# A change to a kernel

A Trainium2 kernel in raw Bass. Each change is traced through the code before it is run; then its result is given, and at the end why.

## The inputs

From the reference program:

~~~python
kernel_name = 'mk_vit_tower_postln_d1_tok_img256_r4_776b69'
~~~

The reference program's inputs, by name, type and shape:

~~~text
x: float32 [16, 3, 96, 96]
L0_tok_W: float32 [64, 768]
L0_tok_b: float32 [64]
L0_attn_Wq: float32 [64, 64]
L0_attn_Wk: float32 [64, 64]
L0_attn_Wv: float32 [64, 64]
L0_ffn_gate_w: float32 [64, 16]
L0_ffn_gate_b: float32 [16]
L0_ffn_w1: float32 [16, 64, 128]
L0_ffn_b1: float32 [16, 128]
L0_ffn_w2: float32 [16, 128, 64]
L0_ffn_b2: float32 [16, 64]
L0_ffn_gamma: float32 [64]
L0_ffn_beta: float32 [64]
~~~

## The kernel

This version passes the check below.

~~~python
from contextlib import ExitStack
import concourse.bass as bass
from concourse import mybir
F32 = mybir.dt.float32
BF16 = mybir.dt.bfloat16
U32 = mybir.dt.uint32
ALU = mybir.AluOpType
ACT = mybir.ActivationFunctionType
AX_X = mybir.AxisListType.X
PATCH = 16
TOPK = 2
EPS = 1e-5
MASKED = -1.0e10
OTHER_IMAGE = -1.0e30
FAR = 4096.0
TABLES = "natural_log_exp_and_others"
WARM = 8
def vit_tower(nc: bass.Bass, x_kt, tokw, small, w1, w2b1, out):
    P, HALVES, CH, HT = x_kt.shape
    D = small.shape[0]
    PAIRS, F = w1.shape[1], w1.shape[2]
    E = 2 * PAIRS
    N = out.shape[1]
    TT = 2 * N
    NT = HT // TT
    SCALE = float(D) ** -0.5
    RING = 2
    assert P == 2 * D == F and NT * TT == HT and out.shape[0] * N == HALVES * HT and CH % 2 == 0
    with ExitStack() as ctx:
        def sb(name, shape, dt=F32):
            return ctx.enter_context(nc.sbuf_tensor(name, shape, dt))
        def sem(name):
            return ctx.enter_context(nc.semaphore(name))
        def bc(ap, shape):
            return ap.to_broadcast(shape)
        xk = sb("xk", [P, HALVES, CH, HT])
        tokwb_sb = sb("tokwb_sb", [P, CH * D + 1])
        tokw_sb = tokwb_sb[:, 0:CH * D].rearrange("p (c d) -> p c d", c=CH)
        tok_b = tokwb_sb[:, CH * D:CH * D + 1]
        small_sb = sb("small_sb", [D, small.shape[1]])
        w1_sb = sb("w1_sb", [P, PAIRS, F])
        w2b1_sb = sb("w2b1_sb", [F, E * D + E])
        w2_sb = w2b1_sb[:, 0:E * D].rearrange("f (e d) -> f e d", e=E)
        b1_sb = w2b1_sb[:, E * D:E * D + E]
        wq, wk, wv = (small_sb[:, D * k:D * (k + 1)] for k in range(3))
        o = 3 * D
        b2 = small_sb[0:E, o:o + D]
        o += D
        gate_w = small_sb[:, o:o + E]
        o += E
        gamma, beta = (small_sb[:, o + k:o + k + 1] for k in range(2))
        gate_b = small_sb[0:E, o + 2:o + 3]
        steps = sb("steps", [1, P])
        minus = sb("minus", [1, P])
        minus2 = sb("minus2", [1, P])
        ones = sb("ones", [1, P])
        first = sb("first", [1, TT])
        second = sb("second", [1, TT])
        first_far = sb("first_far", [1, TT])
        second_far = sb("second_far", [1, TT])
        ident = sb("ident", [TT, TT])
        cen2 = sb("cen2", [P, D])
        mask = sb("mask", [TT, TT])
        other = sb("other", [TT, TT])
        iota_e = sb("iota_e", [TT, E])
        eps_t = sb("eps_t", [TT, 1])
        eps_row = sb("eps_row", [1, 8])
        bwarm = sb("bwarm", [P, 8])
        zeros = sb("zeros", [P, 512], BF16)
        gcen = sb("gcen", [D, D])
        a2 = sb("a2", [P, 2, D])
        wv2 = sb("wv2", [P, D])
        cgc2 = sb("cgc2", [P, D])
        betac = sb("betac", [TT, D])
        hT = sb("hT", [P, HALVES, HT])
        tT = sb("tT", [P, HALVES, HT])
        nsmax = sb("nsmax", [TT, HALVES, NT])
        e_sb = sb("e_sb", [TT, HALVES, NT, TT])
        ssum = sb("ssum", [TT, HALVES, NT])
        srec = sb("srec", [TT, HALVES, NT])
        vs = sb("vs", [TT, HALVES, NT, D])
        sq = sb("sq", [TT, HALVES, 3, NT, D])
        var = sb("var", [TT, HALVES, 3, NT])
        lnv = sb("lnv", [TT, HALVES, 3, NT])
        rstd = sb("rstd", [TT, HALVES, 3, NT])
        y1d = sb("y1d", [TT, HALVES, NT, 2, D])
        yb = sb("yb", [TT, HALVES, NT, D])
        y1T = sb("y1T", [P, HALVES, HT])
        lg = sb("lg", [TT, HALVES, NT, E])
        top = sb("top", [TT, HALVES, NT, 8])
        topi = sb("topi", [TT, HALVES, NT, 8], U32)
        gd = sb("gd", [TT, HALVES, NT])
        gw = sb("gw", [TT, HALVES, NT, TOPK])
        gden = sb("gden", [TT, HALVES, NT])
        hot = sb("hot", [TT, HALVES, NT, TOPK, E])
        g = sb("g", [TT, HALVES, NT, E])
        gT = sb("gT", [E, HALVES, HT])
        grow = sb("grow", [1, HALVES, E * HT])
        gb = sb("gb", [P, HALVES, E, HT])
        hid = sb("hid", [F, HALVES, E, HT])
        moe = sb("moe", [P, HALVES, HT])
        y3 = sb("y3", [TT, HALVES, NT, D])
        fin = sb("fin", [TT, HALVES, NT, D])
        banks = ctx.enter_context(nc.psum_tensor("banks", [P, 8, 512], F32))
        def tiles(bank, width):
            return banks[0:TT, bank, 0:NT * width].rearrange("p (t d) -> p t d", t=NT)
        p_h = [banks[:, b, 0:HT] for b in (0, 4)]
        p_t = [banks[:, b, 0:HT] for b in (1, 5)]
        p_s = [tiles(b, TT) for b in (2, 6)]
        p_v = [tiles(b, D) for b in (3, 7)]
        p_y = [tiles(b, D) for b in (0, 4)]
        p_yT = [banks[:, b, 0:HT] for b in (1, 5)]
        p_lg = [tiles(b, E) for b in (2, 6)]
        p_gT = banks[0:E, 7, 0:HT]
        p_hid = banks[:, 0:4, 0:HT]
        p_moe = [banks[:, b, 0:HT] for b in (5, 6)]
        p_c = [tiles(b, D) for b in (4, 5)]
        p_cg = [tiles(b, D) for b in (7, 4)]
        p_a, p_wv, p_cgc = banks[:, 5, 0:D], banks[:, 6, 0:D], banks[:, 7, 0:D]
        p_beta = banks[0:TT, 7, D:2 * D]
        p_apart, p_iota = banks[0:TT, 6, D:D + TT], banks[0:TT, 6, D + TT:D + TT + E]
        p_apart2 = banks[:, 6, D + TT + E:2 * D + TT + E]
        X_PARTS = tuple((c, c + 2) for c in range(0, CH, 2))
        x_in = [[sem(f"x_in{h}{c}") for c in range(len(X_PARTS))] for h in range(HALVES)]
        tokw_in, small_in, w1_in, w2_in = (sem(n) for n in ("tokw_in", "small_in", "w1_in", "w2_in"))
        eps_row_ready, bwarm_ready, zeros_ready, eps_ready = (
            sem(n) for n in ("eps_row_ready", "bwarm_ready", "zeros_ready", "eps_ready"))
        steps_ready, rows_ready, apart_psum, other_ready = (
            sem(n) for n in ("steps_ready", "rows_ready", "apart_psum", "other_ready"))
        cen_ready, ident_ready, iota_ready, below_ready, mask_ready, gcen_ready = (
            sem(n) for n in ("cen_ready", "ident_ready", "iota_ready", "below_ready", "mask_ready", "gcen_ready"))
        a_psum, wv_psum, late_psum = sem("a_psum"), sem("wv_psum"), sem("late_psum")
        a_ready, wv_ready, late_ready = sem("a_ready"), sem("wv_ready"), sem("late_ready")
        h_psum, h_ready, t_psum, t_ready = sem("h_psum"), sem("h_ready"), sem("t_psum"), sem("t_ready")
        s_psum, smax_ready, e_ready, srec_ready = sem("s_psum"), sem("smax_ready"), sem("e_ready"), sem("srec_ready")
        v_psum, vs_ready, y_psum = sem("v_psum"), sem("vs_ready"), sem("y_psum")
        sq_ready = [sem(f"sq_ready{k}") for k in range(3)]
        var_ready = [sem(f"var_ready{k}") for k in range(3)]
        ln_ready = [sem(f"ln_ready{k}") for k in range(3)]
        rstd_ready = [sem(f"rstd_ready{k}") for k in range(3)]
        y1_ready, yb_ready, yT_psum, yT_ready = sem("y1_ready"), sem("yb_ready"), sem("yT_psum"), sem("yT_ready")
        lg_psum, lg_ready, top_ready, topi_ready = sem("lg_psum"), sem("lg_ready"), sem("top_ready"), sem("topi_ready")
        gd_ready, ge_ready, gden_ready, gw0_ready, gw_ready = (
            sem(n) for n in ("gd_ready", "ge_ready", "gden_ready", "gw0_ready", "gw_ready"))
        hot_ready, hotw_ready, g_ready, gT_psum, gT_ready = (
            sem(n) for n in ("hot_ready", "hotw_ready", "g_ready", "gT_psum", "gT_ready"))
        grow_in = [sem(f"grow_in{h}") for h in range(HALVES)]
        gb_ready = sem("gb_ready")
        hid_psum, hid_relu, hid_ready = sem("hid_psum"), sem("hid_relu"), sem("hid_ready")
        moe_psum, moe_ready, c_psum, cg_psum = sem("moe_psum"), sem("moe_ready"), sem("c_psum"), sem("cg_psum")
        y3_ready, fin_ready, out_done = sem("y3_ready"), sem("fin_ready"), sem("out_done")
        BCASTS = (0, 2, 4, 8, 12, E)
        out_v = out.rearrange("b n d -> (b n) d").rearrange("(h t p) d -> h p t d", h=HALVES, t=NT)
        block = ctx.enter_context(nc.Block())
        @block.sync
        def _(sp):
            sp.dma_start(tokwb_sb[:, :], tokw).then_inc(tokw_in, 16)
            for h in range(HALVES):
                for j, (c0, c1) in enumerate(X_PARTS):
                    sp.dma_start(xk[:, h, c0:c1, :], x_kt[:, h, c0:c1, :]).then_inc(x_in[h][j], 16)
            sp.dma_start(w1_sb[:, :, :], w1).then_inc(w1_in, 16)
            sp.dma_start(w2b1_sb[:, :], w2b1).then_inc(w2_in, 16)
            for h in range(HALVES):
                sp.wait_ge(gT_ready, h + 1)
                sp.dma_start(grow[0:1, h, :].rearrange("o (e n) -> o e n", e=E),
                             gT[:, h, :]).then_inc(grow_in[h], 16)
            for h in range(HALVES):
                sp.wait_ge(fin_ready, h + 1)
                sp.dma_start(out_v[h], fin[:, h, :, :]).then_inc(out_done, 16)
            sp.wait_ge(out_done, 16 * HALVES)
        @block.gpsimd
        def _(pool):
            nc.gpsimd.memset(eps_row[:, :], EPS).then_inc(eps_row_ready, 1)
            pool.wait_ge(eps_row_ready, 1)
            nc.gpsimd.partition_broadcast(bwarm[:, :], eps_row[0:1, :], P).then_inc(bwarm_ready, 1)
            for h in range(HALVES):
                pool.wait_ge(grow_in[h], 16)
                for e0, e1 in zip(BCASTS, BCASTS[1:]):
                    nc.gpsimd.partition_broadcast(
                        gb[:, h, e0:e1, :].rearrange("p e n -> p (e n)"),
                        grow[0:1, h, HT * e0:HT * e1], P).then_inc(gb_ready, e1 - e0)
        @block.scalar
        def _(act):
            def tokens(h):
                act.wait_ge(h_psum, h + 1)
                nc.scalar.activation(hT[:, h, :], p_h[h], ACT.Identity, bias=tok_b).then_inc(h_ready, 1)
            def exps(h):
                act.wait_ge(smax_ready, h + 1)
                for t in range(NT):
                    nc.scalar.activation(e_sb[:, h, t, :], p_s[h][:, t, :], ACT.Exp, bias=nsmax[:, h, t:t + 1],
                                         accum_out=ssum[:, h, t:t + 1]).then_inc(e_ready, 1)
            def squares(h, k, src):
                nc.scalar.activation(sq[:, h, k, :, :], src, ACT.Square, scale=D ** -0.5).then_inc(sq_ready[k], 1)
            def inverse_deviation(h, k):
                act.wait_ge(var_ready[k], h + 1)
                nc.scalar.activation(lnv[:, h, k, :], var[:, h, k, :], ACT.Ln, bias=eps_t[:, :]).then_inc(ln_ready[k], 1)
                act.wait_ge(ln_ready[k], h + 1)
                nc.scalar.activation(rstd[:, h, k, :], lnv[:, h, k, :], ACT.Exp, scale=-0.5).then_inc(rstd_ready[k], 1)
            def yT_copy(h):
                act.wait_ge(yT_psum, h + 1)
                nc.scalar.copy(y1T[:, h, :], p_yT[h]).then_inc(yT_ready, 1)
            def lg_copy(h):
                act.wait_ge(lg_psum, h + 1)
                nc.scalar.copy(lg[:, h, :, :], p_lg[h]).then_inc(lg_ready, 1)
            def gate_exp(h):
                act.wait_ge(gd_ready, h + 1)
                nc.scalar.activation(gw[:, h, :, 1], gd[:, h, :], ACT.Exp).then_inc(ge_ready, 1)
            def gT_copy(h):
                act.wait_ge(gT_psum, h + 1)
                nc.scalar.copy(gT[:, h, :], p_gT).then_inc(gT_ready, 1)
            def relu(h, e):
                act.wait_ge(hid_psum, h * PAIRS + e // 2 + 1)
                nc.scalar.activation(hid[:, h, e, :], p_hid[:, e % 4, :], ACT.Relu,
                                     bias=b1_sb[:, e:e + 1]).then_inc(hid_relu, 1)
            def moe_copy(h):
                act.wait_ge(moe_psum, h + 1)
                nc.scalar.copy(moe[D:P, h, :], p_moe[h][D:P, :]).then_inc(moe_ready, 1)
            def norm1(h):
                act.wait_ge(y_psum, h + 1)
                squares(h, 0, p_y[h])
                inverse_deviation(h, 0)
            def norm2(h):
                act.wait_ge(c_psum, h + 1)
                squares(h, 1, p_c[h])
                inverse_deviation(h, 1)
            def norm3(h):
                act.wait_ge(y3_ready, h + 1)
                squares(h, 2, y3[:, h, :, :])
                inverse_deviation(h, 2)
            act.dma_start(small_sb[:, :], small).then_inc(small_in, 16)
            nc.scalar.preload_act_table_set(TABLES)
            act.wait_ge(a_psum, 1)
            nc.scalar.activation(a2[:, :, :], bc(p_a.unsqueeze(1), [P, 2, D]), ACT.Copy, scale=SCALE).then_inc(a_ready, 1)
            act.wait_ge(tokw_in, 16)
            tokens(0)
            exps(0)
            tokens(1)
            act.wait_ge(eps_ready, 1)
            norm1(0)
            yT_copy(0)
            lg_copy(0)
            exps(1)
            gate_exp(0)
            act.wait_ge(w2_in, 16)
            relu(0, 0)
            relu(0, 1)
            norm1(1)
            relu(0, 2)
            relu(0, 3)
            yT_copy(1)
            gT_copy(0)
            relu(0, 4)
            relu(0, 5)
            lg_copy(1)
            relu(0, 6)
            relu(0, 7)
            gate_exp(1)
            for e in range(8, E):
                relu(0, e)
                if e == 11:
                    gT_copy(1)
            for e in range(E):
                relu(1, e)
            moe_copy(0)
            norm2(0)
            norm3(0)
            moe_copy(1)
            norm2(1)
            norm3(1)
        @block.vector
        def _(dve):
            def t_copy(h):
                dve.wait_ge(t_psum, h + 1)
                nc.vector.tensor_copy(tT[:, h, :], p_t[h]).then_inc(t_ready, 1)
            def softmax_max(h):
                dve.wait_ge(s_psum, h + 1)
                nc.vector.tensor_reduce(nsmax[:, h, :], p_s[h], AX_X, ALU.max, negate=True).then_inc(smax_ready, 1)
            def values(h):
                dve.wait_ge(e_ready, NT * (h + 1))
                nc.vector.reciprocal(srec[:, h, :], ssum[:, h, :]).then_inc(srec_ready, 1)
                dve.wait_ge(srec_ready, h + 1)
                dve.wait_ge(v_psum, h + 1)
                nc.vector.tensor_tensor(vs[:, h, :, :], p_v[h], bc(srec[:, h, :].unsqueeze(2), [TT, NT, D]),
                                        ALU.mult).then_inc(vs_ready, 1)
            def variance(h, k):
                dve.wait_ge(sq_ready[k], h + 1)
                nc.vector.tensor_reduce(var[:, h, k, :], sq[:, h, k, :, :], AX_X, ALU.add).then_inc(var_ready[k], 1)
            def norm1_out(h):
                dve.wait_ge(rstd_ready[0], h + 1)
                shape = [TT, NT, 2, D]
                nc.vector.tensor_tensor(y1d[:, h, :, :, :], bc(p_y[h].unsqueeze(2), shape),
                                        bc(rstd[:, h, 0, :].unsqueeze(2).unsqueeze(3), shape),
                                        ALU.mult).then_inc(y1_ready, 1)
            def y1_beta(h):
                dve.wait_ge(y1_ready, h + 1)
                nc.vector.tensor_tensor(yb[:, h, :, :], y1d[:, h, :, 0, :], bc(betac[:, :].unsqueeze(1), [TT, NT, D]),
                                        ALU.add).then_inc(yb_ready, 1)
            def gates_top(h):
                dve.wait_ge(lg_ready, h + 1)
                for t in range(NT):
                    nc.vector.max(top[:, h, t, :], lg[:, h, t, :]).then_inc(top_ready, 1)
                dve.wait_ge(top_ready, NT * (h + 1))
                nc.vector.tensor_tensor(gd[:, h, :], top[:, h, :, 1], top[:, h, :, 0], ALU.subtract).then_inc(gd_ready, 1)
                for t in range(NT):
                    nc.vector.max_index(topi[:, h, t, :], top[:, h, t, :], lg[:, h, t, :]).then_inc(topi_ready, 1)
            def gates_out(h):
                shape = [TT, NT, TOPK, E]
                dve.wait_ge(ge_ready, h + 1)
                nc.vector.tensor_scalar(gden[:, h, :], gw[:, h, :, 1], 1.0, None, ALU.add).then_inc(gden_ready, 1)
                dve.wait_ge(topi_ready, NT * (h + 1))
                nc.vector.tensor_tensor(hot[:, h, :, :, :], bc(iota_e[:, :].unsqueeze(1).unsqueeze(1), shape),
                                        bc(topi[:, h, :, 0:TOPK].unsqueeze(3), shape),
                                        ALU.is_equal).then_inc(hot_ready, 1)
                dve.wait_ge(gden_ready, h + 1)
                nc.vector.reciprocal(gw[:, h, :, 0], gden[:, h, :]).then_inc(gw0_ready, 1)
                dve.wait_ge(gw0_ready, h + 1)
                nc.vector.tensor_tensor(gw[:, h, :, 1], gw[:, h, :, 1], gw[:, h, :, 0], ALU.mult).then_inc(gw_ready, 1)
                dve.wait_ge(gw_ready, h + 1)
                dve.wait_ge(hot_ready, h + 1)
                nc.vector.tensor_tensor(hot[:, h, :, :, :], hot[:, h, :, :, :],
                                        bc(gw[:, h, :, :].unsqueeze(3), shape), ALU.mult).then_inc(hotw_ready, 1)
                dve.wait_ge(hotw_ready, h + 1)
                nc.vector.tensor_tensor(g[:, h, :, :], hot[:, h, :, 0, :], hot[:, h, :, 1, :],
                                        ALU.add).then_inc(g_ready, 1)
            def gate_hidden(h, e):
                dve.wait_ge(hid_relu, h * E + e + 1)
                dve.wait_ge(gb_ready, h * E + e + 1)
                nc.vector.tensor_tensor(hid[:, h, e, :], hid[:, h, e, :], gb[:, h, e, :], ALU.mult).then_inc(hid_ready, 1)
            def norm2_out(h):
                dve.wait_ge(rstd_ready[1], h + 1)
                dve.wait_ge(cg_psum, h + 1)
                dve.wait_ge(yb_ready, h + 1)
                for t in range(NT):
                    ins = nc.vector.scalar_tensor_tensor(out=y3[:, h, t, :], in0=p_cg[h][:, t, :],
                                                         scalar=rstd[:, h, 1, t:t + 1], in1=yb[:, h, t, :],
                                                         op0=ALU.mult, op1=ALU.add)
                ins.then_inc(y3_ready, 1)
            def norm3_out(h):
                dve.wait_ge(rstd_ready[2], h + 1)
                nc.vector.tensor_tensor(fin[:, h, :, :], y3[:, h, :, :],
                                        bc(rstd[:, h, 2, :].unsqueeze(2), [TT, NT, D]), ALU.mult).then_inc(fin_ready, 1)
            def moe_add(h):
                dve.wait_ge(moe_psum, h + 1)
                nc.vector.tensor_tensor(moe[0:D, h, :], p_moe[h][0:D, :], y1T[0:D, h, :], ALU.add).then_inc(moe_ready, 1)
            nc.vector.memset(zeros[:, :], 0.0).then_inc(zeros_ready, 1)
            nc.vector.memset(steps[:, 0:1], 0.0).then_inc(steps_ready, 1)
            nc.vector.memset(ones[:, :], 1.0).then_inc(rows_ready, 1)
            nc.vector.memset(first[:, 0:N], 1.0).then_inc(rows_ready, 1)
            nc.vector.memset(first[:, N:TT], 0.0).then_inc(rows_ready, 1)
            nc.vector.memset(second[:, 0:N], 0.0).then_inc(rows_ready, 1)
            nc.vector.memset(second[:, N:TT], 1.0).then_inc(rows_ready, 1)
            nc.vector.memset(first_far[:, 0:N], FAR).then_inc(rows_ready, 1)
            nc.vector.memset(first_far[:, N:TT], 0.0).then_inc(rows_ready, 1)
            nc.vector.memset(second_far[:, 0:N], 0.0).then_inc(rows_ready, 1)
            nc.vector.memset(second_far[:, N:TT], FAR).then_inc(rows_ready, 1)
            nc.vector.memset(eps_t[:, :], EPS).then_inc(eps_ready, 1)
            for k in range(7):
                n = 1 << k
                dve.wait_ge(steps_ready, k + 1)
                nc.vector.tensor_scalar(steps[:, n:2 * n], steps[:, 0:n], float(n), None, ALU.add).then_inc(steps_ready, 1)
            dve.wait_ge(steps_ready, 8)
            nc.vector.tensor_scalar(minus[:, :], steps[:, :], -1.0, None, ALU.mult).then_inc(rows_ready, 1)
            nc.vector.tensor_scalar(minus2[:, :].rearrange("o (a d) -> o a d", a=2),
                                    bc(steps[:, 0:D].unsqueeze(1), [1, 2, D]), -1.0, None,
                                    ALU.mult).then_inc(rows_ready, 1)
            dve.wait_ge(apart_psum, 1)
            nc.vector.tensor_scalar(cen2[:, :], p_apart2, 0.0, -1.0 / D, ALU.is_equal, ALU.add).then_inc(cen_ready, 1)
            nc.vector.tensor_scalar(ident[:, :], p_apart, 0.0, None, ALU.is_equal).then_inc(ident_ready, 1)
            nc.vector.tensor_scalar(other[:, :], p_apart, FAR / 2, OTHER_IMAGE, ALU.is_ge, ALU.mult).then_inc(other_ready, 1)
            nc.vector.tensor_scalar(mask[:, :], p_apart, 0.0, MASKED * SCALE, ALU.is_ge, ALU.mult).then_inc(below_ready, 1)
            nc.vector.tensor_copy(iota_e[:, :], p_iota).then_inc(iota_ready, 1)
            dve.wait_ge(other_ready, 1)
            dve.wait_ge(below_ready, 1)
            nc.vector.tensor_tensor(mask[:, :], mask[:, :], other[:, :], ALU.add).then_inc(mask_ready, 1)
            dve.wait_ge(small_in, 16)
            dve.wait_ge(cen_ready, 1)
            nc.vector.tensor_scalar(gcen[:, :], cen2[0:D, :], gamma, None, ALU.mult).then_inc(gcen_ready, 1)
            dve.wait_ge(wv_psum, 1)
            nc.vector.tensor_copy(wv2[:, :], p_wv).then_inc(wv_ready, 1)
            t_copy(0)
            softmax_max(0)
            values(0)
            dve.wait_ge(late_psum, 1)
            nc.vector.tensor_copy(cgc2[:, :], p_cgc).then_inc(late_ready, 1)
            nc.vector.tensor_copy(betac[:, :], p_beta).then_inc(late_ready, 1)
            t_copy(1)
            variance(0, 0)
            softmax_max(1)
            norm1_out(0)
            dve.wait_ge(iota_ready, 1)
            gates_top(0)
            values(1)
            gates_out(0)
            variance(1, 0)
            norm1_out(1)
            dve.wait_ge(late_ready, 2)
            y1_beta(0)
            gates_top(1)
            gates_out(1)
            y1_beta(1)
            for e in range(E):
                gate_hidden(0, e)
            for e in range(E):
                gate_hidden(1, e)
                if e == 3:
                    moe_add(0)
                if e == 5:
                    variance(0, 1)
                if e == 7:
                    norm2_out(0)
                if e == 9:
                    variance(0, 2)
                if e == 11:
                    norm3_out(0)
            moe_add(1)
            variance(1, 1)
            norm2_out(1)
            variance(1, 2)
            norm3_out(1)
        @block.tensor
        def _(pe):
            def embed(h, j):
                pe.wait_ge(x_in[h][j], 16)
                for c in range(*X_PARTS[j]):
                    half = slice(D * (c % 2), D * (c % 2 + 1))
                    mm = nc.tensor.matmul(p_h[h][half, :], tokw_sb[:, c, :], xk[:, h, c, :],
                                          start=(c < 2), stop=(c >= CH - 2))
                if j == len(X_PARTS) - 1:
                    mm.then_inc(h_psum, 1)
            def mask_scores(h):
                nc.tensor.matmul(p_s[h], ident[:, :], bc(mask[:, :].unsqueeze(1), [TT, NT, TT]),
                                 start=True, stop=False, skip_group_check=True)
            def project(h):
                pe.wait_ge(h_ready, h + 1)
                nc.tensor.matmul(p_t[h], a2[:, :, :].rearrange("p a d -> p (a d)"), hT[:, h, :],
                                 start=True, stop=True).then_inc(t_psum, 1)
            def scores(h):
                pe.wait_ge(t_ready, h + 1)
                for t in range(NT):
                    cols = slice(TT * t, TT * (t + 1))
                    mm = nc.tensor.matmul(p_s[h][:, t, :], hT[:, h, cols], tT[:, h, cols],
                                          start=False, stop=True, skip_group_check=True)
                mm.then_inc(s_psum, 1)
            def value_rows(h):
                for t in range(NT):
                    mm = nc.tensor.matmul(p_v[h][:, t, :], hT[:, h, TT * t:TT * (t + 1)], wv2[:, :],
                                          start=True, stop=True)
                mm.then_inc(v_psum, 1)
            def residual(h):
                for t in range(NT):
                    nc.tensor.matmul(p_y[h][:, t, :], hT[:, h, TT * t:TT * (t + 1)], cen2[:, :],
                                     start=(t == 0), stop=False, skip_group_check=True)
            def attend(h):
                pe.wait_ge(vs_ready, h + 1)
                for t in range(NT):
                    mm = nc.tensor.matmul(p_y[h][:, t, :], e_sb[:, h, t, :], vs[:, h, t, :],
                                          start=False, stop=True, skip_group_check=True)
                mm.then_inc(y_psum, 1)
            def y1_transpose(h):
                pe.wait_ge(y1_ready, h + 1)
                for t in range(NT):
                    mm = nc.tensor.transpose(p_yT[h][:, TT * t:TT * (t + 1)],
                                             y1d[:, h, t, :, :].rearrange("p a d -> p (a d)"), ident[:, :])
                mm.then_inc(yT_psum, 1)
            def logits(h):
                nc.tensor.matmul(p_lg[h], bc(gate_b, [E, TT]), bc(ident[0:E, 0:E].unsqueeze(1), [E, NT, E]),
                                 start=True, stop=False, skip_group_check=True)
                pe.wait_ge(yT_ready, h + 1)
                for t in range(NT):
                    mm = nc.tensor.matmul(p_lg[h][:, t, :], y1T[0:D, h, TT * t:TT * (t + 1)], gate_w,
                                          start=False, stop=True, skip_group_check=True)
                mm.then_inc(lg_psum, 1)
            def gates_transpose(h):
                pe.wait_ge(g_ready, h + 1)
                if h:
                    pe.wait_ge(gT_ready, h)
                for t in range(NT):
                    mm = nc.tensor.transpose(p_gT[:, TT * t:TT * (t + 1)], g[:, h, t, :], ident[:, :])
                mm.then_inc(gT_psum, 1)
            def experts_in(h, p):
                i = h * PAIRS + p
                if i >= RING:
                    pe.wait_ge(hid_relu, 2 * (i - RING + 1))
                for r in range(2):
                    rows = slice(D * r, D * (r + 1))
                    mm = nc.tensor.matmul(p_hid[:, (2 * p + r) % 4, :], w1_sb[rows, p, :], y1T[rows, h, :],
                                          start=True, stop=True)
                mm.then_inc(hid_psum, 1)
            def experts_out(h, p):
                pe.wait_ge(hid_ready, h * E + 2 * p + 2)
                for r in range(2):
                    e = 2 * p + r
                    mm = nc.tensor.matmul(p_moe[h][D * r:D * (r + 1), :], w2_sb[:, e, :], hid[:, h, e, :],
                                          start=(p == 0 and r == 1), stop=(p == PAIRS - 1))
                if p == PAIRS - 1:
                    mm.then_inc(moe_psum, 1)
            def experts_bias(h):
                pe.wait_ge(gT_ready, h + 1)
                nc.tensor.matmul(p_moe[h][0:D, :], b2, gT[:, h, :], start=True, stop=False)
            def combine(h):
                pe.wait_ge(moe_ready, 2 * (h + 1))
                for dst, cen, done in ((p_c[h], cen2, c_psum), (p_cg[h], cgc2, cg_psum)):
                    for t in range(NT):
                        mm = nc.tensor.matmul(dst[:, t, :], moe[:, h, TT * t:TT * (t + 1)], cen[:, :],
                                              start=True, stop=True)
                    mm.then_inc(done, 1)
            def keep_warm(n, bank):
                for _ in range(n):
                    nc.tensor.matmul(banks[:, bank, :], zeros[:, 0:P], zeros[:, :], start=True, stop=True)
            pe.wait_ge(zeros_ready, 1)
            keep_warm(4, 4)
            pe.wait_ge(steps_ready, 8)
            pe.wait_ge(rows_ready, 11)
            for k, (rows, cols) in enumerate(((ones, steps), (minus, ones), (first, second_far), (second, first_far))):
                nc.tensor.matmul(p_apart, rows[:, 0:TT], cols[:, 0:TT], start=(k == 0), stop=(k == 3))
            nc.tensor.matmul(p_iota, ones[:, 0:TT], steps[:, 0:E], start=True, stop=True)
            nc.tensor.matmul(p_apart2, ones[:, :], steps[:, 0:D], start=True, stop=False)
            nc.tensor.matmul(p_apart2, minus2[:, :], ones[:, 0:D], start=False, stop=True).then_inc(apart_psum, 1)
            pe.wait_ge(small_in, 16)
            for r in range(2):
                mm = nc.tensor.matmul(p_a[D * r:D * (r + 1), :], wq, wk, start=True, stop=True)
            mm.then_inc(a_psum, 1)
            pe.wait_ge(mask_ready, 1)
            for r in range(2):
                mm = nc.tensor.matmul(p_wv[D * r:D * (r + 1), :], wv, cen2[0:D, :], start=True, stop=True)
            mm.then_inc(wv_psum, 1)
            mask_scores(0)
            pe.wait_ge(tokw_in, 16)
            embed(0, 0)
            embed(0, 1)
            embed(0, 2)
            embed(1, 0)
            pe.wait_ge(a_ready, 1)
            project(0)
            pe.wait_ge(wv_ready, 1)
            value_rows(0)
            scores(0)
            residual(0)
            pe.wait_ge(gcen_ready, 1)
            for r in range(2):
                nc.tensor.matmul(p_cgc[D * r:D * (r + 1), :], cen2[0:D, :], gcen[:, :], start=True, stop=True)
            nc.tensor.matmul(p_beta, bc(beta, [D, TT]), cen2[0:D, :], start=True, stop=True).then_inc(late_psum, 1)
            embed(1, 1)
            embed(1, 2)
            mask_scores(1)
            attend(0)
            project(1)
            pe.wait_ge(late_ready, 2)
            value_rows(1)
            scores(1)
            residual(1)
            y1_transpose(0)
            logits(0)
            pe.wait_ge(w1_in, 16)
            experts_in(0, 0)
            pe.wait_ge(lg_ready, 1)
            experts_in(0, 1)
            attend(1)
            experts_in(0, 2)
            gates_transpose(0)
            y1_transpose(1)
            experts_in(0, 3)
            logits(1)
            for p in range(4, PAIRS):
                experts_in(0, p)
                if p == 5:
                    gates_transpose(1)
            pe.wait_ge(w2_in, 16)
            experts_bias(0)
            for p in range(PAIRS):
                experts_in(1, p)
                experts_out(0, p)
            experts_bias(1)
            experts_out(1, 0)
            combine(0)
            for p in range(1, PAIRS):
                experts_out(1, p)
            pe.wait_ge(sq_ready[1], 1)
            combine(1)
def kernel(**inputs):
    import numpy as np
    import concourse.bacc as bacc
    from concourse.bass_utils import run_bass_kernel_spmd
    a = {k: np.asarray(v) for k, v in inputs.items()}
    x = a["x"]
    B, C, H, W = x.shape
    nh, nw = H // PATCH, W // PATCH
    D, K = a["L0_tok_W"].shape
    E, _, F = a["L0_ffn_w1"].shape
    tokens = B * nh * nw
    ch = K // 128
    xt = x.reshape(B, C, nh, PATCH, nw, PATCH).transpose(1, 3, 5, 0, 2, 4).reshape(ch, 128, 2, tokens // 2)
    gate_b = np.pad(a["L0_ffn_gate_b"], (0, D - E))
    b2 = np.pad(a["L0_ffn_b2"], ((0, D - E), (0, 0)))
    tokw = a["L0_tok_W"].T.reshape(ch, 128, D).transpose(1, 0, 2).reshape(128, ch * D)
    tok_b = np.pad(a["L0_tok_b"], (0, 128 - D))
    arrays = {
        "x_kt": xt.transpose(1, 2, 0, 3),
        "tokw": np.concatenate([tokw, tok_b[:, None]], axis=1),
        "small": np.concatenate([a["L0_attn_Wq"], a["L0_attn_Wk"], a["L0_attn_Wv"], b2, a["L0_ffn_gate_w"],
                                 a["L0_ffn_gamma"][:, None], a["L0_ffn_beta"][:, None], gate_b[:, None]], axis=1),
        "w1": a["L0_ffn_w1"].reshape(E // 2, 2, D, F).transpose(1, 2, 0, 3).reshape(2 * D, E // 2, F),
        "w2b1": np.concatenate([a["L0_ffn_w2"].transpose(1, 0, 2).reshape(F, E * D), a["L0_ffn_b1"].T], axis=1),
    }
    arrays = {k: np.ascontiguousarray(v) for k, v in arrays.items()}
    nc = bacc.Bacc("TRN2", target_bir_lowering=False, num_devices=1)
    args = [nc.dram_tensor(k, v.shape, mybir.dt.from_np(v.dtype), kind="ExternalInput").ap()
            for k, v in arrays.items()]
    out = nc.dram_tensor("out", (B, nh * nw, D), F32, kind="ExternalOutput").ap()
    vit_tower(nc, *args, out)
    r = run_bass_kernel_spmd(nc, [arrays], core_ids=[0])
    return r.results[0]["out"]
~~~

## The check

Each version is built for the chip and then run in the instruction-level simulator with its race detector on. The run must end, and the outputs must be finite and agree with the reference within bounds. A version can fail by a data race, a semaphore race, a deadlock, NaN or inf, wrong values, a read of memory that it has not written, or a refusal by the build. The simulator fills memory that was never written with NaN and refuses most reads of bytes that still belong to an earlier tile.

## Change 1, to the kernel above

~~~diff
--- before.py
+++ after.py
@@ -64,14 +64,13 @@
         other = sb("other", [TT, TT])
         iota_e = sb("iota_e", [TT, E])
         eps_t = sb("eps_t", [TT, 1])
-        eps_row = sb("eps_row", [1, 8])
-        bwarm = sb("bwarm", [P, 8])
         zeros = sb("zeros", [P, 512], BF16)
         gcen = sb("gcen", [D, D])
         a2 = sb("a2", [P, 2, D])
         wv2 = sb("wv2", [P, D])
         cgc2 = sb("cgc2", [P, D])
-        betac = sb("betac", [TT, D])
+        rows = sb("rows", [TT, D + E])
+        betac, gbias = rows[:, 0:D], rows[:, D:D + E]
         hT = sb("hT", [P, HALVES, HT])
         tT = sb("tT", [P, HALVES, HT])
         nsmax = sb("nsmax", [TT, HALVES, NT])
@@ -95,7 +94,6 @@
         hot = sb("hot", [TT, HALVES, NT, TOPK, E])
         g = sb("g", [TT, HALVES, NT, E])
         gT = sb("gT", [E, HALVES, HT])
-        grow = sb("grow", [1, HALVES, E * HT])
         gb = sb("gb", [P, HALVES, E, HT])
         hid = sb("hid", [F, HALVES, E, HT])
         moe = sb("moe", [P, HALVES, HT])
@@ -117,14 +115,13 @@
         p_c = [tiles(b, D) for b in (4, 5)]
         p_cg = [tiles(b, D) for b in (7, 4)]
         p_a, p_wv, p_cgc = banks[:, 5, 0:D], banks[:, 6, 0:D], banks[:, 7, 0:D]
-        p_beta = banks[0:TT, 7, D:2 * D]
+        p_rows = banks[0:TT, 7, D:2 * D + E]
         p_apart, p_iota = banks[0:TT, 6, D:D + TT], banks[0:TT, 6, D + TT:D + TT + E]
         p_apart2 = banks[:, 6, D + TT + E:2 * D + TT + E]
         X_PARTS = tuple((c, c + 2) for c in range(0, CH, 2))
         x_in = [[sem(f"x_in{h}{c}") for c in range(len(X_PARTS))] for h in range(HALVES)]
         tokw_in, small_in, w1_in, w2_in = (sem(n) for n in ("tokw_in", "small_in", "w1_in", "w2_in"))
-        eps_row_ready, bwarm_ready, zeros_ready, eps_ready = (
-            sem(n) for n in ("eps_row_ready", "bwarm_ready", "zeros_ready", "eps_ready"))
+        zeros_ready, eps_ready = sem("zeros_ready"), sem("eps_ready")
         steps_ready, rows_ready, apart_psum, other_ready = (
             sem(n) for n in ("steps_ready", "rows_ready", "apart_psum", "other_ready"))
         cen_ready, ident_ready, iota_ready, below_ready, mask_ready, gcen_ready = (
@@ -144,12 +141,10 @@
             sem(n) for n in ("gd_ready", "ge_ready", "gden_ready", "gw0_ready", "gw_ready"))
         hot_ready, hotw_ready, g_ready, gT_psum, gT_ready = (
             sem(n) for n in ("hot_ready", "hotw_ready", "g_ready", "gT_psum", "gT_ready"))
-        grow_in = [sem(f"grow_in{h}") for h in range(HALVES)]
-        gb_ready = sem("gb_ready")
+        gb_in = [[sem(f"gb_in{h}_{e}") for e in range(E)] for h in range(HALVES)]
         hid_psum, hid_relu, hid_ready = sem("hid_psum"), sem("hid_relu"), sem("hid_ready")
         moe_psum, moe_ready, c_psum, cg_psum = sem("moe_psum"), sem("moe_ready"), sem("c_psum"), sem("cg_psum")
         y3_ready, fin_ready, out_done = sem("y3_ready"), sem("fin_ready"), sem("out_done")
-        BCASTS = (0, 2, 4, 8, 12, E)
         out_v = out.rearrange("b n d -> (b n) d").rearrange("(h t p) d -> h p t d", h=HALVES, t=NT)
         block = ctx.enter_context(nc.Block())
         @block.sync
@@ -162,23 +157,12 @@
             sp.dma_start(w2b1_sb[:, :], w2b1).then_inc(w2_in, 16)
             for h in range(HALVES):
                 sp.wait_ge(gT_ready, h + 1)
-                sp.dma_start(grow[0:1, h, :].rearrange("o (e n) -> o e n", e=E),
-                             gT[:, h, :]).then_inc(grow_in[h], 16)
+                for e in range(E):
+                    sp.dma_start(gb[:, h, e, :], bc(gT[e:e + 1, h, :].unsqueeze(1), [1, P, HT])).then_inc(gb_in[h][e], 16)
             for h in range(HALVES):
                 sp.wait_ge(fin_ready, h + 1)
                 sp.dma_start(out_v[h], fin[:, h, :, :]).then_inc(out_done, 16)
             sp.wait_ge(out_done, 16 * HALVES)
-        @block.gpsimd
-        def _(pool):
-            nc.gpsimd.memset(eps_row[:, :], EPS).then_inc(eps_row_ready, 1)
-            pool.wait_ge(eps_row_ready, 1)
-            nc.gpsimd.partition_broadcast(bwarm[:, :], eps_row[0:1, :], P).then_inc(bwarm_ready, 1)
-            for h in range(HALVES):
-                pool.wait_ge(grow_in[h], 16)
-                for e0, e1 in zip(BCASTS, BCASTS[1:]):
-                    nc.gpsimd.partition_broadcast(
-                        gb[:, h, e0:e1, :].rearrange("p e n -> p (e n)"),
-                        grow[0:1, h, HT * e0:HT * e1], P).then_inc(gb_ready, e1 - e0)
         @block.scalar
         def _(act):
             def tokens(h):
@@ -199,9 +183,6 @@
             def yT_copy(h):
                 act.wait_ge(yT_psum, h + 1)
                 nc.scalar.copy(y1T[:, h, :], p_yT[h]).then_inc(yT_ready, 1)
-            def lg_copy(h):
-                act.wait_ge(lg_psum, h + 1)
-                nc.scalar.copy(lg[:, h, :, :], p_lg[h]).then_inc(lg_ready, 1)
             def gate_exp(h):
                 act.wait_ge(gd_ready, h + 1)
                 nc.scalar.activation(gw[:, h, :, 1], gd[:, h, :], ACT.Exp).then_inc(ge_ready, 1)
@@ -238,25 +219,20 @@
             act.wait_ge(eps_ready, 1)
             norm1(0)
             yT_copy(0)
-            lg_copy(0)
             exps(1)
             gate_exp(0)
             act.wait_ge(w2_in, 16)
             relu(0, 0)
             relu(0, 1)
+            relu(0, 2)
+            gT_copy(0)
             norm1(1)
-            relu(0, 2)
             relu(0, 3)
             yT_copy(1)
-            gT_copy(0)
-            relu(0, 4)
-            relu(0, 5)
-            lg_copy(1)
-            relu(0, 6)
-            relu(0, 7)
-            gate_exp(1)
-            for e in range(8, E):
+            for e in range(4, E):
                 relu(0, e)
+                if e == 8:
+                    gate_exp(1)
                 if e == 11:
                     gT_copy(1)
             for e in range(E):
@@ -293,9 +269,12 @@
                                         ALU.mult).then_inc(y1_ready, 1)
             def y1_beta(h):
                 dve.wait_ge(y1_ready, h + 1)
-                nc.vector.tensor_tensor(yb[:, h, :, :], y1d[:, h, :, 0, :], bc(betac[:, :].unsqueeze(1), [TT, NT, D]),
+                nc.vector.tensor_tensor(yb[:, h, :, :], y1d[:, h, :, 0, :], bc(betac.unsqueeze(1), [TT, NT, D]),
                                         ALU.add).then_inc(yb_ready, 1)
             def gates_top(h):
+                dve.wait_ge(lg_psum, h + 1)
+                nc.vector.tensor_tensor(lg[:, h, :, :], p_lg[h], bc(gbias.unsqueeze(1), [TT, NT, E]),
+                                        ALU.add).then_inc(lg_ready, 1)
                 dve.wait_ge(lg_ready, h + 1)
                 for t in range(NT):
                     nc.vector.max(top[:, h, t, :], lg[:, h, t, :]).then_inc(top_ready, 1)
@@ -324,7 +303,7 @@
                                         ALU.add).then_inc(g_ready, 1)
             def gate_hidden(h, e):
                 dve.wait_ge(hid_relu, h * E + e + 1)
-                dve.wait_ge(gb_ready, h * E + e + 1)
+                dve.wait_ge(gb_in[h][e], 16)
                 nc.vector.tensor_tensor(hid[:, h, e, :], hid[:, h, e, :], gb[:, h, e, :], ALU.mult).then_inc(hid_ready, 1)
             def norm2_out(h):
                 dve.wait_ge(rstd_ready[1], h + 1)
@@ -382,24 +361,27 @@
             values(0)
             dve.wait_ge(late_psum, 1)
             nc.vector.tensor_copy(cgc2[:, :], p_cgc).then_inc(late_ready, 1)
-            nc.vector.tensor_copy(betac[:, :], p_beta).then_inc(late_ready, 1)
+            nc.vector.tensor_copy(rows[:, :], p_rows).then_inc(late_ready, 1)
             t_copy(1)
             variance(0, 0)
             softmax_max(1)
             norm1_out(0)
             dve.wait_ge(iota_ready, 1)
+            dve.wait_ge(late_ready, 2)
             gates_top(0)
+            gates_out(0)
             values(1)
-            gates_out(0)
             variance(1, 0)
             norm1_out(1)
-            dve.wait_ge(late_ready, 2)
             y1_beta(0)
+            for e in range(2):
+                gate_hidden(0, e)
             gates_top(1)
+            gate_hidden(0, 2)
             gates_out(1)
+            for e in range(3, E):
+                gate_hidden(0, e)
             y1_beta(1)
-            for e in range(E):
-                gate_hidden(0, e)
             for e in range(E):
                 gate_hidden(1, e)
                 if e == 3:
@@ -463,12 +445,9 @@
                                              y1d[:, h, t, :, :].rearrange("p a d -> p (a d)"), ident[:, :])
                 mm.then_inc(yT_psum, 1)
             def logits(h):
-                nc.tensor.matmul(p_lg[h], bc(gate_b, [E, TT]), bc(ident[0:E, 0:E].unsqueeze(1), [E, NT, E]),
-                                 start=True, stop=False, skip_group_check=True)
                 pe.wait_ge(yT_ready, h + 1)
                 for t in range(NT):
-                    mm = nc.tensor.matmul(p_lg[h][:, t, :], y1T[0:D, h, TT * t:TT * (t + 1)], gate_w,
-                                          start=False, stop=True, skip_group_check=True)
+                    mm = nc.tensor.matmul(p_lg[h][:, t, :], y1T[0:D, h, TT * t:TT * (t + 1)], gate_w, start=True, stop=True)
                 mm.then_inc(lg_psum, 1)
             def gates_transpose(h):
                 pe.wait_ge(g_ready, h + 1)
@@ -508,7 +487,14 @@
                 for _ in range(n):
                     nc.tensor.matmul(banks[:, bank, :], zeros[:, 0:P], zeros[:, :], start=True, stop=True)
             pe.wait_ge(zeros_ready, 1)
-            keep_warm(4, 4)
+            keep_warm(8, 4)
+            pe.wait_ge(small_in, 16)
+            for r in range(2):
+                mm = nc.tensor.matmul(p_a[D * r:D * (r + 1), :], wq, wk, start=True, stop=True)
+            mm.then_inc(a_psum, 1)
+            pe.wait_ge(tokw_in, 16)
+            embed(0, 0)
+            embed(0, 1)
             pe.wait_ge(steps_ready, 8)
             pe.wait_ge(rows_ready, 11)
             for k, (rows, cols) in enumerate(((ones, steps), (minus, ones), (first, second_far), (second, first_far))):
@@ -516,30 +502,27 @@
             nc.tensor.matmul(p_iota, ones[:, 0:TT], steps[:, 0:E], start=True, stop=True)
             nc.tensor.matmul(p_apart2, ones[:, :], steps[:, 0:D], start=True, stop=False)
             nc.tensor.matmul(p_apart2, minus2[:, :], ones[:, 0:D], start=False, stop=True).then_inc(apart_psum, 1)
-            pe.wait_ge(small_in, 16)
-            for r in range(2):
-                mm = nc.tensor.matmul(p_a[D * r:D * (r + 1), :], wq, wk, start=True, stop=True)
-            mm.then_inc(a_psum, 1)
+            embed(0, 2)
+            keep_warm(1, 3)
+            pe.wait_ge(cen_ready, 1)
             pe.wait_ge(mask_ready, 1)
             for r in range(2):
                 mm = nc.tensor.matmul(p_wv[D * r:D * (r + 1), :], wv, cen2[0:D, :], start=True, stop=True)
             mm.then_inc(wv_psum, 1)
-            mask_scores(0)
-            pe.wait_ge(tokw_in, 16)
-            embed(0, 0)
-            embed(0, 1)
-            embed(0, 2)
-            embed(1, 0)
             pe.wait_ge(a_ready, 1)
             project(0)
+            mask_scores(0)
             pe.wait_ge(wv_ready, 1)
             value_rows(0)
             scores(0)
             residual(0)
+            embed(1, 0)
             pe.wait_ge(gcen_ready, 1)
             for r in range(2):
                 nc.tensor.matmul(p_cgc[D * r:D * (r + 1), :], cen2[0:D, :], gcen[:, :], start=True, stop=True)
-            nc.tensor.matmul(p_beta, bc(beta, [D, TT]), cen2[0:D, :], start=True, stop=True).then_inc(late_psum, 1)
+            nc.tensor.matmul(p_rows[:, 0:D], bc(beta, [D, TT]), cen2[0:D, :], start=True, stop=True)
+            nc.tensor.matmul(p_rows[:, D:D + E], bc(gate_b, [E, TT]), ident[0:E, 0:E], start=True,
+                             stop=True).then_inc(late_psum, 1)
             embed(1, 1)
             embed(1, 2)
             mask_scores(1)
@@ -549,27 +532,32 @@
             value_rows(1)
             scores(1)
             residual(1)
+            keep_warm(2, 1)
             y1_transpose(0)
+            keep_warm(2, 5)
             logits(0)
             pe.wait_ge(w1_in, 16)
             experts_in(0, 0)
             pe.wait_ge(lg_ready, 1)
             experts_in(0, 1)
+            keep_warm(6, 5)
+            gates_transpose(0)
+            experts_in(0, 2)
             attend(1)
-            experts_in(0, 2)
-            gates_transpose(0)
+            experts_in(0, 3)
+            keep_warm(2, 5)
             y1_transpose(1)
-            experts_in(0, 3)
+            experts_in(0, 4)
             logits(1)
-            for p in range(4, PAIRS):
+            for p in range(5, PAIRS):
                 experts_in(0, p)
-                if p == 5:
-                    gates_transpose(1)
             pe.wait_ge(w2_in, 16)
             experts_bias(0)
             for p in range(PAIRS):
                 experts_in(1, p)
                 experts_out(0, p)
+                if p == 0:
+                    gates_transpose(1)
             experts_bias(1)
             experts_out(1, 0)
             combine(0)
~~~

### Trace

1. The hunks in order.
   - `eps_row`, `bwarm` and `grow` go; `betac` becomes a view of `rows` [TT, D+E], with `gbias` beside it.
   - `p_beta` becomes `p_rows`, bank 7, columns D to 2D+E.
   - Semaphores `eps_row_ready`, `bwarm_ready`, `grow_in` and `gb_ready` go; `gb_in[h][e]` arrives.
   - Sync: one broadcasting DMA per expert row of `gT` into `gb`. The whole gpsimd block goes.
   - Scalar: `lg_copy` goes; `gT_copy(0)` moves after `relu(0, 2)`, `norm1(1)` after that; `gate_exp(1)` follows `relu(0, 8)`, `gT_copy(1)` still follows `relu(0, 11)`.
   - Vector: `gates_top` adds `gbias` itself; `gate_hidden` waits `gb_in`; `gates_out(0)` moves before `values(1)`; the `gate_hidden(0, ...)` calls are interleaved.
   - Tensor: `logits` loses its bias matmul; `p_a`, embeds and apart are reordered; `keep_warm` on banks 4, 3, 1 and 5; `gates_transpose(0)` moves before `attend(1)`, `gates_transpose(1)` into the second expert loop.

2. Sizes. P = 2D = F, so with P = 128 D is 64. `BCASTS = (0, 2, 4, 8, 12, E)` and an even E make E at least 14, with 16 the natural reading (PAIRS = 8). 32 `gb_in` semaphores replace three; the total is near 110, under the 256 that the Trainium skill gives per core.

3. New names. Does the tensor block's loop variable `rows` damage the buffer `rows`? That loop binds a local of the tensor function; the vector function assigns no `rows`, so `tensor_copy(rows[:, :], p_rows)` reaches the buffer. All D+E columns of `p_rows` are written by two matmuls before `late_psum`. The second reads `ident`; the preceding `mask_ready` wait covers it, since `ident` is written earlier on the in-order vector queue, ahead of the waits on `other_ready` and `below_ready`. `late_ready` 2 is awaited before `gates_top(0)`, so `gbias` and `betac` are written before use.

4. The broadcast DMA. Source `[1, P, HT]`, from one partition with a repeated step; destination `[P, HT]`. Element counts agree, the source names only partition e in dim 0, and a source may repeat. The former `grow` copy also paired [1, E, HT] with [E, HT]. Each transfer has its own semaphore reaching 16, and `gT_ready` h+1 precedes it. Closed.

5. Early banks. `keep_warm(8, 4)` precedes `embed(1, 0)` into bank 4 on the same queue. `keep_warm(1, 3)` precedes `value_rows(0)`. `p_wv` in bank 6 waits `mask_ready`, after the vector reads of `p_apart`, `p_apart2` and `p_iota`. `residual(0)` overwrites bank 0 after `project(0)` waited `h_ready` 1. No conflict here.

6. Later warmers. `keep_warm(2, 1)` overwrites `p_t[0]`, read before `t_ready` 1, which `scores(0)` awaited. Bank 5 held `p_t[1]`; `scores(1)` awaited `t_ready` 2. The six further warmers on bank 5 come before `y1_transpose(1)`. Each closes on its named wait.

7. `logits(0)` writes bank 2 after `attend(0)` waited `vs_ready` 1, past `exps(0)`. `experts_in(0, 1)` rewrites bank 2 after `lg_ready` 1, now incremented by the vector add that reads `p_lg[0]`. Closed.

8. Bank 7 next. `p_v = [tiles(b, D) for b in (3, 7)]` puts `p_v[1]` in bank 7, partitions 0 to TT, columns 0 to NT*D. `p_gT = banks[0:E, 7, 0:HT]` is the same bank on partitions 0 to E from column 0. Which wait stands between the read of `p_v[1]` and the write of `p_gT`? `values(1)` reads `p_v[1]` on vector and increments `vs_ready` to 2. `gates_transpose(0)` waits only `g_ready` 1, since h = 0 skips the `gT_ready` wait.

9. The vector order is now `gates_top(0)`, `gates_out(0)`, `values(1)`. The last op of `gates_out(0)` increments `g_ready` to 1 before `values(1)` begins. Formerly `values(1)` came first, so `g_ready` implied the read. On tensor, `attend(1)`, which waits `vs_ready` 2, now follows `gates_transpose(0)`. The last waits passed before the transposes are `lg_ready` 1 and `g_ready` 1; neither they nor any earlier wait there follows `values(1)`. In turn `values(1)` waits `e_ready` 2*NT, `srec_ready` 2 and `v_psum` 2, none following the transpose. Write and read overlap and nothing orders them. After `g_ready`, vector still has a reciprocal and a semaphore wait before its read, while tensor may start at once. The Trainium skill also says that two engines on one bank and quadrant collide.

10. The remaining cross-engine order, checked for a cycle. ACT increments `hid_relu` 12 times through `relu(0, 11)`, then `gT_copy(1)` waits `gT_psum` 2. That comes from `gates_transpose(1)`, issued on tensor after `experts_in(1, 0)` and `experts_out(0, 0)`. With PAIRS = 8, `experts_in(1, 0)` has i = 8 and waits `hid_relu` >= 2*(8-2+1) = 14. Only 12 can have arrived, because `relu(0, 12)` stands behind `gT_copy(1)`. ACT and tensor wait on each other. With E = 14 the count would be 12 and would pass, so this rests on E being 16 or more.

11. Does the run reach step 9 before step 10? `gates_transpose(0)` needs `ge_ready` 1 from `gate_exp(0)`, after `exps(1)`, which needs `smax_ready` 2 from `softmax_max(1)`, issued earlier on vector. All are met. `values(1)` then runs with its inputs present. Both accesses execute long before tensor stops at `experts_in(1, 0)`.

12. Two faults stand: the unordered bank 7 pair, present on every schedule and met first, and a later cycle through `gT_copy(1)`. With the race detector on, the forecast is that the overlap of `p_gT` with `p_v[1]` is reported first; the hang would be the outcome if that report came only at the end.

Verdict before the run: it fails with a data race (chance of passing: 2 in 100).

### Result

The version failed with a data race.

~~~text
PsumBankConflict: PSUM bank conflict (core 0): DVE READ(banks) and the earlier PE WRITE(banks) both use PSUM bank 7, partitions 0-31, and nothing orders them: the earlier instruction is PE instruction #94 and engine DVE is only synchronized with PE instructions through #80.
Prior Instruction I-619 :  PE Matmult out=[dt.float32@banks_set+3800:[[4096, 16], [1, 72]]] in=[dt.float32@ident_set:[[72, 72], [1, 72]], dt.float32@g_set+48:[[128, 72], [1, 16]]] start_tensor_calc=True stop_tensor_calc=True is_transpose=True tile_size=(128, 32) tile_position=(0, 0)  update:S[gT_psum]++1
Current Instruction I-336 : DVE TensorTensor wait:S[v_psum]>=2 out=[dt.float32@vs_set+256:[[512, 72], [1, 256]]] in=[dt.float32@banks_set+3584:[[4096, 72], [1, 256]], dt.float32@srec_set+4:[[8, 72], [1, 4], [0, 64]]] op=AluOpType.mult  update:S[vs_ready]++1
~~~

## Trying a fix

Steps 8 and 9 found it: DVE I-336, `values(1)`, reads bank 7 against PE I-619 (#94), `gates_transpose(0)`; DVE knows PE only through #80. A `vs_ready` wait supplies the order and keeps the new order of calls. Step 10's cycle is mended too: `gT_copy(1)` moves behind `relu(0, 13)`.

~~~diff
--- before.py
+++ after.py
@@ -234,5 +234,5 @@
                 if e == 8:
                     gate_exp(1)
-                if e == 11:
+                if e == 13:
                     gT_copy(1)
             for e in range(E):
@@ -452,4 +452,5 @@
             def gates_transpose(h):
                 pe.wait_ge(g_ready, h + 1)
+                pe.wait_ge(vs_ready, HALVES)
                 if h:
                     pe.wait_ge(gT_ready, h)
~~~

`vs_ready` 2 follows the read of `p_v[1]`, and `values(1)` needs only work issued before `gates_transpose(0)`, so the new wait closes no cycle. With E = 16, `relu(0, 13)` brings `hid_relu` to the 14 that `experts_in(1, 0)` awaits, so `gates_transpose(1)` can be reached. What remains is a later fault hidden by the first, such as in the broadcast DMAs, which had not run; a pass is likely. Chance of passing: 88 in 100.

The patched version passed the check.

The run confirms the race is gone; no chip run was made. It does not show by itself that moving `gT_copy(1)` was needed. The patch cures the race. It gives up the start of `gates_transpose(0)` before `values(1)` has read; `attend(1)` placed ahead would order the same. The new wait adds nothing for half 1, as `attend(1)` has already passed it. "which had not run" of the broadcast DMAs is not shown by the message.

## Why change 1 failed

The deciding rule is the Trainium skill's PSUM page: two engines on one bank and quadrant need a semaphore between them. Before the change there were two protections: `g_ready` 1 was raised behind `values(1)` on vector, and `attend(1)` stood ahead of the transposes on tensor.

A chip could be harmed: nothing keeps the values from being overwritten before they are read, and the accesses may also collide.

The trace in hindsight. The forecast was right. Step 9 decided it, with step 8 naming the shared bank.

Step 6 undercounts in "The six further warmers on bank 5": six is `keep_warm(6, 5)` alone, and with the `keep_warm(2, 5)` before it and the one after it there are ten. The order they close on still holds.

Step 10 assumed E = 16; the 16-partition transpose output confirms it, and its cycle recounts. No run reached that hang.

To carry over. When a change reorders work on any queue, list the PSUM tensors that share a bank and a quadrant, and check that every two accesses there from different engines, reads and writes alike, are still ordered by a semaphore wait, directly or through a chain of waits.
